# A change to a kernel

A Trainium2 kernel in raw Bass. Each change is traced through the code before it is run; then its result is given, and at the end why.

## The inputs

From the reference program:

~~~python
kernel_name = 'mk_adj_preln_d1_adj_r2_d31cf9'
_drawn_inputs = setup_inputs
def setup_inputs(seed: int=0):
    np.random.seed(seed)
    _w = jnp.asarray
    def _rec_inputs():
        import jax
        import jax.numpy as jnp
        _gk = jax.random.key(seed)
        x = 7.22e-05 + 1 * jax.random.normal(jax.random.fold_in(_gk, 1), (32, 256, 512), jnp.float32)
        _w = (1.0 + jnp.arange(256, dtype=jnp.float32)) ** (-0.5)
        _w = _w / _w.mean()
        _pij = jnp.clip(0.03125 * _w[:, None] * _w[None, :], 0.0, 1.0)
        _a = jax.random.uniform(jax.random.fold_in(_gk, 2), (32, 256, 256)) < _pij
        _a = jnp.logical_or(_a, jnp.swapaxes(_a, -1, -2))
        _a = jnp.logical_or(_a, jnp.eye(256, dtype=bool))
        _af = _a.astype(jnp.float32)
        _af = _af * jax.random.uniform(jax.random.fold_in(_gk, 3), (32, 256, 256), jnp.float32, 0.05, 4.42607)
        adj = _af
        return (x, adj)
    x, adj = _rec_inputs()
    def _L0_gnn_setup():
        import jax, jax.numpy as jnp
        import numpy as np
        NUM_HEADS = 16
        key = jax.random.key(seed)
        ks = jax.random.split(key, 7)
        B, N, D = (16, 256, 512)
        return {'x': jax.random.normal(ks[0], (B, N, D), dtype=jnp.float32), 'spatial_encoding': jax.random.normal(ks[1], (B, N, N), dtype=jnp.float32), 'edge_encoding': jax.random.normal(ks[2], (B, N, N), dtype=jnp.float32), 'Wq': jax.random.normal(ks[3], (D, D), dtype=jnp.float32) * D ** (-0.5), 'Wk': jax.random.normal(ks[4], (D, D), dtype=jnp.float32) * D ** (-0.5), 'Wv': jax.random.normal(ks[5], (D, D), dtype=jnp.float32) * D ** (-0.5), 'Wo': jax.random.normal(ks[6], (D, D), dtype=jnp.float32) * D ** (-0.5)}
    _L0_gnn_all = _L0_gnn_setup()
    _L0_gnn_in = {k: v for k, v in _L0_gnn_all.items() if k in ('Wq', 'Wk', 'Wv', 'Wo')}
    del _L0_gnn_all
    return {'x': x, 'adj': adj, 'L0_gnn_Wq': _L0_gnn_in['Wq'], 'L0_gnn_Wk': _L0_gnn_in['Wk'], 'L0_gnn_Wv': _L0_gnn_in['Wv'], 'L0_gnn_Wo': _L0_gnn_in['Wo']}
def setup_inputs(seed=0):
    import zlib
    import numpy as np
    out = dict(_drawn_inputs(seed))
    spreads = {}
    factors = {'L0_gnn_Wq': 2.92, 'L0_gnn_Wk': 2.868}
    for name, (base, spread) in spreads.items():
        noise = np.random.default_rng([zlib.crc32(name.encode()), seed]).standard_normal(out[name].shape)
        drawn = base * np.exp(spread * noise) if base else spread * noise
        out[name] = jnp.asarray(drawn.astype(out[name].dtype))
    for name, factor in factors.items():
        out[name] = (out[name] * factor).astype(out[name].dtype)
    return out
~~~

## The kernel

This version passes the check below. Parts that the changes do not touch are left out, as marked.

~~~python
from contextlib import ExitStack
import concourse.bass as bass
from concourse import mybir
ALU = mybir.AluOpType
ACT = mybir.ActivationFunctionType
AX_X = mybir.AxisListType.X
F32 = mybir.dt.float32
F32R = mybir.dt.float32r
F16 = mybir.dt.float16
I32 = mybir.dt.int32
P = 128
HEADS = 16
EPS = 1e-5
GREATEST = 3.4e38
EXPONENT = 0x7F800000
LEAST_SCALE = 2.0 ** -100
W_TOP, H_TOP = 2.0 ** 14, 2.0 ** 9
PRODUCTS = {"qk": 24, "v": 12, "y": 12, "h": 4, "o": 4}
JOBS = {
    0: [("qk", 3, 0, 0, 12)],
    1: [("qk", 3, 0, 12, 24), ("v", 2, 0, 0, 2)],
    2: [("v", 2, 0, 2, 12), ("v", 3, 0, 0, 3)],
    3: [("v", 3, 0, 3, 12), ("o", 1, -1, 0, 4)],
    4: [("h", 0, 1, 0, 4), ("y", 0, -1, 0, 6)],
    5: [("y", 0, -1, 6, 9), ("h", 1, 1, 0, 4), ("y", 0, -1, 9, 12)],
    6: [("qk", 0, 1, 0, 12)],
    7: [("qk", 0, 1, 12, 24)],
    8: [("qk", 1, 1, 0, 12)],
    9: [("qk", 1, 1, 12, 24)],
    10: [("qk", 2, 1, 0, 12)],
    11: [("qk", 2, 1, 12, 24)],
    12: [("y", 1, -1, 0, 6)],
    13: [("y", 1, -1, 6, 12), ("o", 0, 0, 0, 4)],
    14: [("v", 0, 1, 0, 12)],
    15: [("v", 1, 1, 0, 12)],
}
ORDER = [j[:2] for hh in range(HEADS) for j in JOBS[hh] if j[3] == 0]
BANK = {job: i % 2 for i, job in enumerate(ORDER)}
LAST_JOBS = {15: [("y", 0, 0, 0, 6), ("y", 1, 0, 0, 6)]}
PER_BATCH = {"h": 2, "qk": 4, "v": 4, "o": 2, "y": 2}
AHEAD = 3
SCORE_BANK = [hh % 3 for hh in range(HEADS - 1)] + [1]
def bank_before(hh):
    return next(n for n in range(1, HEADS) if SCORE_BANK[hh - n] == SCORE_BANK[hh])
def jobs_at(hh, first, last):
    here = [j for j in JOBS[hh] if not (first and j[2] < 0) and not (last and j[2] > 0)]
    return here + (LAST_JOBS.get(hh, []) if last else [])
def ended_before(hh, first, last):
    if hh:
        return [j[:3] for j in jobs_at(hh - 1, first, last)
                if j[4] == PRODUCTS[j[0]]]
    return [(kind, n, d - 1) for kind, n, d, _, end in JOBS[HEADS - 1]
            if end == PRODUCTS[kind] and not (first and d < 1)]
def attention_block(nc, x, adj, wq, wk, wv, wo_t, out):
    B, N, D = x.shape
    NT = N // P
    KT = D // P
    HD = D // HEADS
    G = P // HD
    HALF = D // 2
    HH = HEADS // 2
    VW = 2 * HD + 2
    ONES, LOW = HD, HD + 1
    FREE = 3 * HD
    PAIRS = HEADS // 2
    UNTOP = 1.0 / (W_TOP * H_TOP)
    HALF_SCALE = 0.5 * float(D) ** -0.5
    STACKED = 16 * 3
    assert NT == 2 and KT == 4 and G == 4 and HD == 32
    x_d = x.rearrange("b (t p) d -> b p t d", p=P)
    adj_d = adj.rearrange("b (t p) m -> b p t m", p=P)
    out_d = out.rearrange("b (t p) d -> b p t d", p=P)
    with ExitStack() as ctx:
        def sb(name, shape, dt=F32):
            return ctx.enter_context(nc.sbuf_tensor(name, shape, dt))
        def psum(name):
            return ctx.enter_context(nc.psum_tensor(name, [P, 512], F32))
        def sem(name):
            return ctx.enter_context(nc.semaphore(name))
        WQ, WK, WV = range(3)
# ... lines 81 to 84 left out
        TURNS = [(WQ, 0), (WK, 0), (WV, 0), (WV, 1), (WQ, 1), (WK, 1)]
        x_in = sb("x_in", [P, NT, D])
        x_res = sb("x_res", [P, NT, D])
# ... lines 88 to 94 left out
        adj_in = sb("adj_in", [P, NT, N])
        adj_now = sb("adj_now", [P, NT, N])
        minus = [sb(f"minus{i}", [P, 2, NT, N]) for i in range(2)]
        BOUND = N // 4
        bounds = sb("bounds", [P, 4, 2 * NT, BOUND + 1])
        fold1 = [sb(f"fold1_{i}", [P, 2 * NT, N // 2]) for i in range(2)]
        some = [sb(f"some{i}", [P, 2 * NT]) for i in range(2)]
        factor = [sb(f"factor{i}", [P, 2 * NT]) for i in range(2)]
        o_raw = [sb(f"o_raw{i}", [P, 2 * NT, VW - 1]) for i in range(2)]
        probs = [sb(f"probs{i}", [P, NT, N]) for i in range(2)]
        pT_hi = [sb(f"pT_hi{i}", [P, NT, N], F16) for i in range(4)]
        pT_lo = [sb(f"pT_lo{i}", [P, NT, N], F16) for i in range(4)]
        o = sb("o", [P, NT, D])
        oT_hi = sb("oT_hi", [P, KT, N], F32R)
        oT_lo = sb("oT_lo", [P, KT, N], F32R)
        w_scale = sb("w_scale", [P, 3, 3, KT])
        EXTENT, SCALE, UNSCALE = range(3)
# ... lines 112 to 117 left out
        minus_half = sb("minus_half", [P, NT])
        rstd = sb("rstd", [P, NT])
        ident = sb("ident", [P, P])
        s_ps = [psum(f"s_ps{i}") for i in range(3)]
        pT_ps = [psum(f"pT_ps{i}") for i in range(2)]
        o_ps = psum("o_ps")
        o_sums = o_ps[:, :].rearrange("p (q c) -> p q c", c=P)
        job_ps = [psum(f"job_ps{i}") for i in range(2)] + [s_ps[0]]
        turn_ps = [pT_ps, s_ps[0:2], [s_ps[2], o_ps]]
        w_loaded = [[sem(f"w_loaded{i}_{half}") for half in range(2)] for i in range(3)]
        wo_loaded = [sem(f"wo_loaded{half}") for half in range(2)]
        w_extent, w_scales = sem("w_extent"), sem("w_scales")
        w_scaled, w_turned = sem("w_scaled"), sem("w_turned")
        w_high, w_split = sem("w_high"), sem("w_split")
# ... lines 132 to 134 left out
        x_loaded, adj_loaded, res_loaded = sem("x_loaded"), sem("adj_loaded"), sem("res_loaded")
        adj_copied = sem("adj_copied")
# ... lines 137 to 142 left out
        o_scaled = sem("o_scaled")
        stacked = [sem(f"stacked{j}") for j in range(G)]
        scores_ready, shifted, exp_done = sem("scores_ready"), sem("shifted"), sem("exp_done")
        pT_ready, pT_high, pT_split = sem("pT_ready"), sem("pT_high"), sem("pT_split")
        pv_done, folded1 = sem("pv_done"), sem("folded1")
        folded2 = sem("folded2")
        some_ready, rcp_ready = sem("some_ready"), sem("rcp_ready")
# ... lines 150 to 155 left out
        def settled(engine, name):
            engine.sem_inc(went_on[name], 1)
        def weight_waits(engine, i, half):
            engine.wait_ge(w_split, TURNS.index((i, half)) + 1)
        def bank(kind, n, b):
            if isinstance(b, int) and (kind, n, b) == ("h", 1, 0):
                return 1 - BANK[kind, n]
            if isinstance(b, int) and (kind, n, b) == ("o", 1, B - 1):
                return 2
            return BANK[kind, n]
        def count(kind, n, b):
            return b * PER_BATCH[kind] + (n + 1)
        def head_no(b, hh):
            return b * HEADS + hh
        def stack_count(half, b):
            return b * (2 * STACKED) + STACKED * (half + 1)
        @block.sync
        def _(sp):
            def stack(half, b, first):
                sp.wait_ge(taken["qk"], count("qk", 2 * half + 1, b))
                settled(sp, "sp")
                if not first:
                    sp.wait_ge(scores_ready, head_no(b, 0) + (HH * (half + 1) - HEADS))
                    settled(sp, "sp")
                for j in range(G):
                    for r, pair in enumerate((slice(1, 3), slice(0, 3, 2), slice(1, 4, 2))):
                        sp.dma_start(qk_stack[HD * r:HD * (r + 1), half, j, :, :, :].bitcast(F32),
                                     qk_parts[HD * j:HD * (j + 1), half, pair, :, :].bitcast(F32)
                                     ).then_inc(stacked[j], 16)
            def load_tokens(b):
                sp.wait_ge(h_ready, b)
                settled(sp, "sp")
                sp.dma_start(x_in[:, :, :], x_d[b]).then_inc(x_loaded, 16)
# ... lines 189 to 194 left out
            for half in range(2):
                sp.dma_start(wo_in[half][:, :, :],
                             wo_t.rearrange("(k p) n -> p k n", p=P)[:, 2 * half:2 * half + 2, :]
                             ).then_inc(wo_loaded[half], 16)
            sp.dma_start(x_res[:, :, :], x_d[0]).then_inc(res_loaded, 16)
            load_tokens(1)
            stack(0, 0, True)
            def body(b, first, last):
                if not last:
                    sp.wait_ge(adj_copied, b + 1)
                    settled(sp, "sp")
                    sp.dma_start(adj_in[:, :, :], adj_d[b + 1]).then_inc(adj_loaded, 16)
                stack(1, b, first)
                if not (last or isinstance(b, int) and b + 2 == B):
                    load_tokens(b + 2)
                if not first:
                    store(b - 1, 0)
                if not last:
                    stack(0, b + 1, False)
                if not first:
                    store(b - 1, 1)
                    sp.dma_start(x_res[:, :, :], x_d[b]).then_inc(res_loaded, 16)
            def store(b, t):
                sp.wait_ge(y_ready, b * NT + (t + 1))
                settled(sp, "sp")
                sp.dma_start(out_d[b, :, t, :], y[:, t, :]).then_inc(stored[t], 16)
            body(0, True, False)
            with sp.Fori(1, B - 2) as b:
# ... lines 223 to 230 left out
        def _(pe):
# ... lines 232 to 288 left out
            def scores(b, hh, early=False):
                if hh % HH < G:
                    pe.wait_ge(stacked[hh % G], stack_count(hh // HH, b))
                if not early:
                    pe.wait_ge(shifted, head_no(b, hh) + (1 - bank_before(hh)))
                stack = qk_stack[:, hh // HH, hh % G, :, hh % HH // G, :]
                for t in range(NT):
                    end = nc.tensor.matmul(s_ps[SCORE_BANK[hh]][:, t * N:(t + 1) * N], stack[:, 0, t * P:(t + 1) * P],
                                           stack[:, 1, :], start=True, stop=True)
                end.then_inc(scores_ready, 1)
            def transpose_probs(b, hh, early):
                pe.wait_ge(exp_done, head_no(b, hh) + 1)
                if not early:
                    pe.wait_ge(pT_split, head_no(b, hh) - 1)
                for m in range(NT):
                    for t in range(NT):
                        end = nc.tensor.transpose(pT_ps[hh % 2][:, m * N + t * P:m * N + (t + 1) * P],
                                                  probs[hh % 2][:, t, m * P:(m + 1) * P], ident[:, :])
                end.then_inc(pT_ready, 1)
            def values(b, hh, early):
                if hh % HH == 0:
                    pe.wait_ge(taken["v"], count("v", 2 * (hh // HH) + 1, b))
                if hh % 2 == 0 and not early:
                    pe.wait_ge(factor_ready, b * PAIRS + hh // 2)
                pe.wait_ge(pT_split, head_no(b, hh) + 1)
                for t in range(NT):
                    q = (hh % 2) * NT + t
                    ps = o_ps[:, q * P:(q + 1) * P]
                    for m in range(NT):
                        hi = pT_hi[hh % 4][:, m, t * P:(t + 1) * P]
                        lo = pT_lo[hh % 4][:, m, t * P:(t + 1) * P]
                        v = v_parts[:, m, hh, :]
                        nc.tensor.matmul(ps[:, 0:LOW + HD], hi, v[:, 0:LOW + HD], start=m == 0, stop=False)
                        end = nc.tensor.matmul(ps[:, 0:HD + 1], lo, v[:, 0:HD + 1], start=False, stop=m == NT - 1)
                end.then_inc(pv_done, 1)
            def turn(i, half):
                at = TURNS.index((i, half))
                pe.wait_ge(w_scaled, at + 1)
                if at >= 3:
                    pe.wait_ge(w_split, at - 2)
                for k in range(KT):
                    for t in range(2):
                        col = (k % 2) * HALF + t * P
                        end = nc.tensor.transpose(turn_ps[at % 3][k // 2][:, col:col + P],
                                                  w_in[i][:, 2 * half + t, k * P:(k + 1) * P], ident[:, :])
                end.then_inc(w_turned, 1)
            pe.wait_ge(constants, 3)
            for n in range(2):
                job("h", n, 0, 0, 4, 0)
# ... lines 338 to 347 left out
            turn(WK, 1)
            weight_waits(pe, WV, 0)
            job("v", 0, 0, 0, 12, 0)
            weight_waits(pe, WK, 1)
            for hh in range(AHEAD):
                scores(0, hh, True)
            job("qk", 2, 0, 0, 24, 0)
            job("v", 1, 0, 0, 12, 0)
            def body(b, first, last):
                for hh in range(HEADS):
                    transpose_probs(b, hh, first and hh < 2)
                    if hh + AHEAD < HEADS:
                        scores(b, hh + AHEAD)
                    elif not last:
                        scores(b + 1, hh + AHEAD - HEADS)
                    for was in range(hh - 2, hh) if hh % 2 == 0 else ():
                        if was >= 0:
                            values(b, was, first and was < 2)
                        elif not first:
# ... lines 367 to 371 left out
            body(0, True, False)
            pe.wait_ge(wo_split, 2)
            with pe.Fori(1, B - 1) as b:
                body(b, False, False)
            body(B - 1, False, True)
            for hh in range(HEADS - 2, HEADS):
                values(B - 1, hh, False)
            job("o", 1, -1, 0, 4, B)
            for n in range(NT):
                job("y", n, -1, 6, 12, B)
        @block.scalar
        def _(act):
# ... lines 384 to 389 left out
            def high_weight(i, half):
                at = TURNS.index((i, half))
                act.wait_ge(w_turned, at + 1)
                for j in range(2):
                    end = nc.scalar.activation(w_hi[i][:, 2 * j:2 * j + 2, half * HALF:(half + 1) * HALF],
                                               turn_ps[at % 3][j][:, :].rearrange("p (k n) -> p k n", k=2), ACT.Copy)
                end.then_inc(w_high, 1)
            def high_out_weight(half):
                act.wait_ge(o_scaled, half + 1)
                nc.scalar.activation(wo_hi[:, 2 * half:2 * half + 2, :], wo_in[half][:, :, :],
                                     ACT.Copy).then_inc(wo_high, 1)
# ... lines 401 to 425 left out
            def copy_outputs(b, pair, early):
                act.wait_ge(pv_done, head_no(b, 2 * pair + 2))
                if not early:
                    act.wait_ge(o_ready, b * PAIRS + (pair - 1))
                nc.scalar.activation(o_raw[pair % 2][:, :, :],
                                     o_ps[:, :].rearrange("p (q c) -> p q c", c=P)[:, :, 0:LOW + HD],
                                     ACT.Copy).then_inc(o_copied, 1)
            def exponentials(b, hh, early):
                act.wait_ge(shifted, head_no(b, hh) + 1)
                if not early:
                    act.wait_ge(pT_ready, head_no(b, hh) - 1)
                for t in range(NT):
                    end = nc.scalar.activation(probs[hh % 2][:, t, :], minus[hh // 2 % 2][:, hh % 2, t, :], ACT.Exp,
                                               bias=bounds[:, hh // 2 % 4, 2 * (hh % 2) + t, BOUND:BOUND + 1],
                                               scale=-1.0)
                end.then_inc(exp_done, 1)
            def high_probs(b, hh, early):
                act.wait_ge(pT_ready, head_no(b, hh) + 1)
                if not early:
                    act.wait_ge(pv_done, head_no(b, hh) - 3)
                nc.scalar.activation(pT_hi[hh % 4][:, :, :], pT_ps[hh % 2][:, :].rearrange("p (m n) -> p m n", m=NT),
                                     ACT.Copy).then_inc(pT_high, 1)
            def copy_adj(b):
                act.wait_ge(adj_loaded, (b + 1) * 16)
                if not (isinstance(b, int) and b == 0):
                    act.wait_ge(shifted, head_no(b, 0))
                nc.scalar.activation(adj_now[:, :, :], adj_in[:, :, :], ACT.Copy).then_inc(adj_copied, 1)
            scale_weight(WQ, 0)
# ... lines 454 to 476 left out
            def body(b, first, last):
                for hh in range(HEADS):
                    if hh % 2:
                        if hh > 1:
                            copy_outputs(b, hh // 2 - 1, first and hh < 7)
                        elif not first:
                            copy_outputs(b - 1, PAIRS - 1, False)
                    if hh + 1 < HEADS:
                        exponentials(b, hh + 1, first and hh + 1 < 2)
                    elif not last:
                        exponentials(b + 1, 0, False)
                    for kind, n, d in ended_before(hh, first, last):
                        take(kind, n, b + d, first and (kind, d) in (("v", 0), ("qk", 0)))
                    if hh == HEADS - 3 and not last:
                        copy_adj(b + 1)
                    high_probs(b, hh, first and hh < 4)
            body(0, True, False)
            with act.Fori(1, B - 1) as b:
                body(b, False, False)
            body(B - 1, False, True)
            copy_outputs(B - 1, PAIRS - 1, False)
            take("o", 1, B - 1)
            for n in range(NT):
                take("y", n, B - 1)
        @block.vector
        def _(dve):
            def moments_of(b):
                dve.wait_ge(x_loaded, (b + 1) * 16)
                for t in range(NT):
                    end = nc.vector.bn_stats(stats[:, t, :], x_in[:, t, :])
                end.then_inc(stats_done, 1)
                dve.wait_ge(stats_done, b + 1)
                settled(dve, "dve")
                for t in range(NT):
                    end = nc.vector.bn_aggr(mean_var[:, t, :], stats[:, t, :])
                end.then_inc(moments, 1)
            def weight_scales(i, half):
                part = slice(2 * half, 2 * half + 2)
                at = 3 * TURNS.index((i, half))
                dve.wait_ge(w_loaded[i][half], 16)
                nc.vector.tensor_reduce(w_scale[:, i, EXTENT, part], w_in[i][:, part, :], AX_X, ALU.max,
                                        apply_absolute_value=True).then_inc(w_extent, 1)
                dve.wait_ge(w_extent, at + 1)
                nc.vector.tensor_scalar(w_scale[:, i, EXTENT, part], w_scale[:, i, EXTENT, part], LEAST_SCALE,
                                        1.0 / W_TOP, ALU.max, ALU.mult).then_inc(w_extent, 1)
                dve.wait_ge(w_extent, at + 2)
                nc.vector.tensor_scalar(w_scale[:, i, SCALE, part].bitcast(I32),
                                        w_scale[:, i, EXTENT, part].bitcast(I32),
                                        EXPONENT, None, ALU.bitwise_and).then_inc(w_extent, 1)
                dve.wait_ge(w_extent, at + 3)
                nc.vector.reciprocal(w_scale[:, i, UNSCALE, part], w_scale[:, i, SCALE, part]).then_inc(w_scales, 1)
# ... lines 528 to 533 left out
            def low_weight(i, half):
                at = TURNS.index((i, half))
                dve.wait_ge(w_high, at + 1)
                for j in range(2):
                    cols = slice(half * HALF, (half + 1) * HALF)
                    end = nc.vector.tensor_tensor(
                        w_lo[i][:, 2 * j:2 * j + 2, cols],
                        turn_ps[at % 3][j][:, :].rearrange("p (k n) -> p k n", k=2),
                        w_hi[i][:, 2 * j:2 * j + 2, cols], ALU.subtract)
                end.then_inc(w_split, 1)
            def take(kind, n, b):
                if kind == "y":
                    return
# ... lines 547 to 569 left out
            def shift(b, hh, early):
                pair = hh // 2
                if hh % 2 == 0 and not early:
                    dve.wait_ge(folded1, b * PAIRS + (pair - 1))
                    dve.wait_ge(exp_done, head_no(b, hh) - 2)
                if hh == 0:
                    dve.wait_ge(adj_copied, b + 1)
                dve.wait_ge(scores_ready, head_no(b, hh) + 1)
                settled(dve, "dve")
                for t in range(NT):
                    end = nc.vector.tensor_tensor_reduce(
                        out=minus[pair % 2][:, hh % 2, t, :], in0=s_ps[SCORE_BANK[hh]][:, t * N:(t + 1) * N],
                        in1=adj_now[:, t, :], scale=-2.0, scalar=GREATEST, op0=ALU.add, op1=ALU.min,
                        accum_out=bounds[:, pair % 4, 2 * (hh % 2) + t, BOUND:BOUND + 1])
                end.then_inc(shifted, 1)
            def low_probs(b, hh, early):
                dve.wait_ge(pT_high, head_no(b, hh) + 1)
                nc.vector.tensor_tensor(pT_lo[hh % 4][:, :, :], pT_ps[hh % 2][:, :].rearrange("p (m n) -> p m n", m=NT),
                                        pT_hi[hh % 4][:, :, :], ALU.subtract).then_inc(pT_split, 1)
            def any_nonzero(b, pair):
                dve.wait_ge(folded2, b * PAIRS + (pair + 1))
                nc.vector.tensor_reduce(some[pair % 2][:, :], bounds[:, pair % 4, :, :], AX_X, ALU.max,
                                        apply_absolute_value=True).then_inc(some_ready, 1)
                dve.wait_ge(o_copied, b * PAIRS + (pair + 1))
                nc.vector.reciprocal(o_sums[:, :, FREE], o_sums[:, :, ONES]).then_inc(rcp_ready, 1)
            def factors(b, pair, early):
                dve.wait_ge(some_ready, b * PAIRS + (pair + 1))
                dve.wait_ge(rcp_ready, b * PAIRS + (pair + 1))
                if not early:
                    dve.wait_ge(o_ready, b * PAIRS + (pair - 1))
                nc.vector.scalar_tensor_tensor(factor[pair % 2][:, :], some[pair % 2][:, :], 0.0,
                                               o_sums[:, :, FREE], ALU.not_equal, ALU.mult).then_inc(factor_ready, 1)
# ... lines 602 to 611 left out
            weight_scales(WV, 1)
            for n in range(2):
                take("qk", n, 0)
            low_weight(WV, 0)
            low_weight(WV, 1)
            weight_scales(WQ, 1)
            weight_scales(WK, 1)
# ... lines 619 to 623 left out
            take("qk", 2, 0)
            for hh in range(2):
                shift(0, hh, True)
            def body(b, first, last):
                for hh in range(HEADS):
                    if hh + 2 < HEADS:
                        shift(b, hh + 2, first and hh + 2 < 4)
                    elif not last:
                        shift(b + 1, hh + 2 - HEADS, False)
                    pair = None
                    if hh % 2 and not (first and hh == 1):
                        pair = (b, hh // 2 - 1) if hh > 1 else (b - 1, PAIRS - 1)
                        any_nonzero(*pair)
                    for kind, n, d in ended_before(hh, first, last):
                        take(kind, n, b + d)
                    if pair:
                        factors(*pair, first and hh < 6)
                    low_probs(b, hh, first and hh < 2)
                    if not last and hh == 0:
                        moments_of(b + 1)
            body(0, True, False)
            with dve.Fori(1, B - 1) as b:
                body(b, False, False)
            body(B - 1, False, True)
            any_nonzero(B - 1, PAIRS - 1)
            factors(B - 1, PAIRS - 1, False)
            take("o", 1, B - 1)
        @block.gpsimd
        def _(pool):
# ... lines 653 to 676 left out
            def divide(b, pair):
                pool.wait_ge(factor_ready, b * PAIRS + (pair + 1))
                nc.gpsimd.tensor_tensor(o_raw[pair % 2][:, :, 0:HD], o_raw[pair % 2][:, :, 0:HD],
                                        o_raw[pair % 2][:, :, LOW:LOW + HD], ALU.add).then_inc(o_added, 1)
                pool.wait_ge(o_added, b * PAIRS + (pair + 1))
                col = 2 * pair * HD
                nc.gpsimd.tensor_tensor(
                    o[:, :, col:col + 2 * HD].rearrange("p t (h d) -> p h t d", h=2),
                    o_raw[pair % 2][:, :, 0:HD].rearrange("p (h t) d -> p h t d", h=2),
                    factor[pair % 2][:, :].rearrange("p (h t) -> p h t", h=2).unsqueeze(3).to_broadcast([P, 2, NT, HD]),
                    ALU.mult).then_inc(o_ready, 1)
            def residual(b, t):
                if t == 0:
                    pool.wait_ge(res_loaded, (b + 1) * 16)
                pool.wait_ge(taken["y"], count("y", t, b))
                nc.gpsimd.tensor_tensor(y[:, t, :], y[:, t, :], x_res[:, t, :], ALU.add).then_inc(y_ready, 1)
            def fold(b, pair, early):
                src = minus[pair % 2][:, :, :, :].rearrange("p h t n -> p (h t) n")
                f1, f2 = fold1[pair % 2], bounds[:, pair % 4, :, 0:BOUND]
                pool.wait_ge(shifted, head_no(b, 2 * pair + 2))
                nc.gpsimd.tensor_tensor(f1[:, :, :], src[:, :, 0:N // 2], src[:, :, N // 2:N],
                                        ALU.add).then_inc(folded1, 1)
                pool.wait_ge(folded1, b * PAIRS + (pair + 1))
                if not early:
                    pool.wait_ge(some_ready, b * PAIRS + (pair - 1))
                nc.gpsimd.tensor_tensor(f2, f1[:, :, 0:N // 4], f1[:, :, N // 4:N // 2],
                                        ALU.add).then_inc(folded2, 1)
            def low_out_weight(half):
                pool.wait_ge(wo_high, half + 1)
                nc.gpsimd.tensor_tensor(wo_lo[:, 2 * half:2 * half + 2, :], wo_in[half][:, :, :],
                                        wo_hi[:, 2 * half:2 * half + 2, :].bitcast(F32),
                                        ALU.subtract).then_inc(wo_split, 1)
# ... lines 709 to 717 left out
            for half in range(2):
                low_out_weight(half)
            pool.wait_ge(wo_split, 2)
            fold(0, 0, True)
            def body(b, first, last):
                for hh in range(HEADS):
                    if hh % 2 == 1:
                        if hh + 2 < HEADS:
                            fold(b, hh // 2 + 1, first and hh // 2 + 1 < 2)
                        elif not last:
                            fold(b + 1, 0, False)
                        if hh > 1:
                            divide(b, hh // 2 - 1)
                        elif not first:
                            divide(b - 1, PAIRS - 1)
                    if not last and hh == 1:
                        normalise(b + 1, False)
                    for kind, n, d in ended_before(hh, first, last):
                        if kind == "y":
                            residual(b + d, n)
            body(0, True, False)
            with pool.Fori(1, B - 1) as b:
                body(b, False, False)
            body(B - 1, False, True)
            divide(B - 1, PAIRS - 1)
            for t in range(NT):
                residual(B - 1, t)
_OUT = (32, 256, 512)
def kernel(x, adj, L0_gnn_Wq, L0_gnn_Wk, L0_gnn_Wv, L0_gnn_Wo):
# ... lines 747 to 759 left out
    args = [nc.dram_tensor(name, a.shape, mybir.dt.from_np(a.dtype), kind="ExternalInput").ap()
            for name, a in laid_out.items()]
    out = nc.dram_tensor("out", _OUT, mybir.dt.float32, kind="ExternalOutput").ap()
# ... lines 763 to 766 left out
~~~

## The check

Each version is built for the chip and then run in the instruction-level simulator with its race detector on. The run must end, and the outputs must be finite and agree with the reference within bounds. A version can fail by a data race, a semaphore race, a deadlock, NaN or inf, wrong values, a read of memory that it has not written, or a refusal by the build. The simulator fills memory that was never written with NaN and refuses most reads of bytes that still belong to an earlier tile. The race detector takes semaphore waits and drains, with what follows from them, as order. Queue order serves between TensorE's matmuls and transposes, except in the row-tile case below; on another engine it does not order a compute instruction's write after an earlier compute instruction's read, whatever the distance. It also counts as data races, when nothing orders them, two engines on one PSUM bank and 32-partition quadrant, reads included; two matmuls from different row tiles of one tiling mode into one bank and quadrant; and two Pool instructions in which different Q7 cores both read or both write the same 16 partitions, the cores being counted from each operand's start partition. A wait on an engine's compute instruction covers its earlier compute instructions. Most reads of SBUF or PSUM bytes last written under another tensor's name are refused, padding included.

## Change 1, to the kernel above

~~~diff
--- before.py
+++ after.py
@@ -17,40 +17,40 @@
 W_TOP, H_TOP = 2.0 ** 14, 2.0 ** 9
 PRODUCTS = {"qk": 24, "v": 12, "y": 12, "h": 4, "o": 4}
 JOBS = {
-    0: [("qk", 3, 0, 0, 12)],
-    1: [("qk", 3, 0, 12, 24), ("v", 2, 0, 0, 2)],
+    0: [("qk", 3, 0, 0, 13)],
+    1: [("qk", 3, 0, 13, 24), ("v", 2, 0, 0, 2)],
     2: [("v", 2, 0, 2, 12), ("v", 3, 0, 0, 3)],
-    3: [("v", 3, 0, 3, 12), ("o", 1, -1, 0, 4)],
-    4: [("h", 0, 1, 0, 4), ("y", 0, -1, 0, 6)],
-    5: [("y", 0, -1, 6, 9), ("h", 1, 1, 0, 4), ("y", 0, -1, 9, 12)],
-    6: [("qk", 0, 1, 0, 12)],
-    7: [("qk", 0, 1, 12, 24)],
-    8: [("qk", 1, 1, 0, 12)],
-    9: [("qk", 1, 1, 12, 24)],
-    10: [("qk", 2, 1, 0, 12)],
-    11: [("qk", 2, 1, 12, 24)],
-    12: [("y", 1, -1, 0, 6)],
-    13: [("y", 1, -1, 6, 12), ("o", 0, 0, 0, 4)],
-    14: [("v", 0, 1, 0, 12)],
-    15: [("v", 1, 1, 0, 12)],
+    3: [("v", 3, 0, 3, 12), ("y", 0, -1, 0, 2)],
+    4: [("h", 0, 1, 0, 4), ("y", 0, -1, 2, 6)],
+    5: [("h", 1, 1, 0, 4), ("qk", 0, 1, 0, 6)],
+    6: [("qk", 0, 1, 6, 16), ("o", 1, -1, 0, 4)],
+    7: [("qk", 0, 1, 16, 24), ("qk", 1, 1, 0, 6)],
+    8: [("qk", 1, 1, 6, 18)],
+    9: [("qk", 1, 1, 18, 24), ("qk", 2, 1, 0, 8)],
+    10: [("qk", 2, 1, 8, 22)],
+    11: [("qk", 2, 1, 22, 24), ("y", 0, -1, 6, 11)],
+    12: [("y", 0, -1, 11, 12), ("y", 1, -1, 0, 5)],
+    13: [("y", 1, -1, 5, 12)],
+    14: [("o", 0, 0, 0, 4), ("v", 0, 1, 0, 10)],
+    15: [("v", 0, 1, 10, 12), ("v", 1, 1, 0, 12)],
 }
-ORDER = [j[:2] for hh in range(HEADS) for j in JOBS[hh] if j[3] == 0]
-BANK = {job: i % 2 for i, job in enumerate(ORDER)}
+BANK = {("qk", 3): 0, ("v", 2): 1, ("v", 3): 2, ("y", 0): 0, ("h", 0): 1, ("h", 1): 2, ("qk", 0): 1, ("o", 1): 2,
+        ("qk", 1): 2, ("qk", 2): 1, ("y", 1): 2, ("o", 0): 0, ("v", 0): 1, ("v", 1): 2}
 LAST_JOBS = {15: [("y", 0, 0, 0, 6), ("y", 1, 0, 0, 6)]}
+TAKEN_AT_ONCE = [("h", 0), ("h", 1)]
 PER_BATCH = {"h": 2, "qk": 4, "v": 4, "o": 2, "y": 2}
 AHEAD = 3
-SCORE_BANK = [hh % 3 for hh in range(HEADS - 1)] + [1]
-def bank_before(hh):
-    return next(n for n in range(1, HEADS) if SCORE_BANK[hh - n] == SCORE_BANK[hh])
 def jobs_at(hh, first, last):
     here = [j for j in JOBS[hh] if not (first and j[2] < 0) and not (last and j[2] > 0)]
     return here + (LAST_JOBS.get(hh, []) if last else [])
 def ended_before(hh, first, last):
     if hh:
         return [j[:3] for j in jobs_at(hh - 1, first, last)
-                if j[4] == PRODUCTS[j[0]]]
+                if j[4] == PRODUCTS[j[0]] and j[:2] not in TAKEN_AT_ONCE]
     return [(kind, n, d - 1) for kind, n, d, _, end in JOBS[HEADS - 1]
-            if end == PRODUCTS[kind] and not (first and d < 1)]
+            if end == PRODUCTS[kind] and not (first and (d < 1 or (kind, n) == ("v", 0)))]
+def ended_in(hh, first, last):
+    return [j[:3] for j in jobs_at(hh, first, last) if j[:2] in TAKEN_AT_ONCE]
 def attention_block(nc, x, adj, wq, wk, wv, wo_t, out):
     B, N, D = x.shape
     NT = N // P
@@ -101,9 +101,8 @@
         some = [sb(f"some{i}", [P, 2 * NT]) for i in range(2)]
         factor = [sb(f"factor{i}", [P, 2 * NT]) for i in range(2)]
         o_raw = [sb(f"o_raw{i}", [P, 2 * NT, VW - 1]) for i in range(2)]
-        probs = [sb(f"probs{i}", [P, NT, N]) for i in range(2)]
-        pT_hi = [sb(f"pT_hi{i}", [P, NT, N], F16) for i in range(4)]
-        pT_lo = [sb(f"pT_lo{i}", [P, NT, N], F16) for i in range(4)]
+        p_parts = [sb(f"p_parts{i}", [P, 2, NT, N], F16) for i in range(4)]
+        pT = [sb(f"pT{i}", [P, 2 * NT * NT, P], F16) for i in range(4)]
         o = sb("o", [P, NT, D])
         oT_hi = sb("oT_hi", [P, KT, N], F32R)
         oT_lo = sb("oT_lo", [P, KT, N], F32R)
@@ -118,12 +117,12 @@
         minus_half = sb("minus_half", [P, NT])
         rstd = sb("rstd", [P, NT])
         ident = sb("ident", [P, P])
-        s_ps = [psum(f"s_ps{i}") for i in range(3)]
-        pT_ps = [psum(f"pT_ps{i}") for i in range(2)]
+        s_ps = [psum(f"s_ps{i}") for i in range(2)]
+        probs = [psum(f"probs{i}") for i in range(2)]
         o_ps = psum("o_ps")
         o_sums = o_ps[:, :].rearrange("p (q c) -> p q c", c=P)
-        job_ps = [psum(f"job_ps{i}") for i in range(2)] + [s_ps[0]]
-        turn_ps = [pT_ps, s_ps[0:2], [s_ps[2], o_ps]]
+        job_ps = [psum(f"job_ps{i}") for i in range(3)]
+        turn_ps = [probs, s_ps]
         w_loaded = [[sem(f"w_loaded{i}_{half}") for half in range(2)] for i in range(3)]
         wo_loaded = [sem(f"wo_loaded{half}") for half in range(2)]
         w_extent, w_scales = sem("w_extent"), sem("w_scales")
@@ -143,7 +142,7 @@
         o_scaled = sem("o_scaled")
         stacked = [sem(f"stacked{j}") for j in range(G)]
         scores_ready, shifted, exp_done = sem("scores_ready"), sem("shifted"), sem("exp_done")
-        pT_ready, pT_high, pT_split = sem("pT_ready"), sem("pT_high"), sem("pT_split")
+        p_high, p_split, p_turned = sem("p_high"), sem("p_split"), sem("p_turned")
         pv_done, folded1 = sem("pv_done"), sem("folded1")
         folded2 = sem("folded2")
         some_ready, rcp_ready = sem("some_ready"), sem("rcp_ready")
@@ -158,10 +157,8 @@
         def weight_waits(engine, i, half):
             engine.wait_ge(w_split, TURNS.index((i, half)) + 1)
         def bank(kind, n, b):
-            if isinstance(b, int) and (kind, n, b) == ("h", 1, 0):
-                return 1 - BANK[kind, n]
             if isinstance(b, int) and (kind, n, b) == ("o", 1, B - 1):
-                return 2
+                return 1
             return BANK[kind, n]
         def count(kind, n, b):
             return b * PER_BATCH[kind] + (n + 1)
@@ -199,21 +196,33 @@
             sp.dma_start(x_res[:, :, :], x_d[0]).then_inc(res_loaded, 16)
             load_tokens(1)
             stack(0, 0, True)
+            def turn_probs(b, hh, early):
+                sp.wait_ge(p_split, head_no(b, hh) + 1)
+                settled(sp, "sp")
+                if not early:
+                    sp.wait_ge(pv_done, head_no(b, hh) - 3)
+                    settled(sp, "sp")
+                sp.dma_start_transpose(pT[hh % 4][:, :, :],
+                                       p_parts[hh % 4][:, :, :, :].rearrange("p a t n -> p (a t n)")
+                                       ).then_inc(p_turned, 16)
             def body(b, first, last):
-                if not last:
-                    sp.wait_ge(adj_copied, b + 1)
-                    settled(sp, "sp")
-                    sp.dma_start(adj_in[:, :, :], adj_d[b + 1]).then_inc(adj_loaded, 16)
-                stack(1, b, first)
-                if not (last or isinstance(b, int) and b + 2 == B):
-                    load_tokens(b + 2)
-                if not first:
-                    store(b - 1, 0)
-                if not last:
-                    stack(0, b + 1, False)
-                if not first:
-                    store(b - 1, 1)
-                    sp.dma_start(x_res[:, :, :], x_d[b]).then_inc(res_loaded, 16)
+                for hh in range(HEADS):
+                    turn_probs(b, hh, first and hh < 4)
+                    if hh == 0 and not last:
+                        sp.wait_ge(adj_copied, b + 1)
+                        settled(sp, "sp")
+                        sp.dma_start(adj_in[:, :, :], adj_d[b + 1]).then_inc(adj_loaded, 16)
+                        if not (isinstance(b, int) and b + 2 == B):
+                            load_tokens(b + 2)
+                    if hh == 1:
+                        stack(1, b, first)
+                    if hh == 9 and not last:
+                        stack(0, b + 1, False)
+                    if hh == 14 and not first:
+                        store(b - 1, 0)
+                    if hh == 15 and not first:
+                        store(b - 1, 1)
+                        sp.dma_start(x_res[:, :, :], x_d[b]).then_inc(res_loaded, 16)
             def store(b, t):
                 sp.wait_ge(y_ready, b * NT + (t + 1))
                 settled(sp, "sp")
@@ -290,33 +299,23 @@
                 if hh % HH < G:
                     pe.wait_ge(stacked[hh % G], stack_count(hh // HH, b))
                 if not early:
-                    pe.wait_ge(shifted, head_no(b, hh) + (1 - bank_before(hh)))
+                    pe.wait_ge(shifted, head_no(b, hh) - 1)
                 stack = qk_stack[:, hh // HH, hh % G, :, hh % HH // G, :]
                 for t in range(NT):
-                    end = nc.tensor.matmul(s_ps[SCORE_BANK[hh]][:, t * N:(t + 1) * N], stack[:, 0, t * P:(t + 1) * P],
+                    end = nc.tensor.matmul(s_ps[hh % 2][:, t * N:(t + 1) * N], stack[:, 0, t * P:(t + 1) * P],
                                            stack[:, 1, :], start=True, stop=True)
                 end.then_inc(scores_ready, 1)
-            def transpose_probs(b, hh, early):
-                pe.wait_ge(exp_done, head_no(b, hh) + 1)
-                if not early:
-                    pe.wait_ge(pT_split, head_no(b, hh) - 1)
-                for m in range(NT):
-                    for t in range(NT):
-                        end = nc.tensor.transpose(pT_ps[hh % 2][:, m * N + t * P:m * N + (t + 1) * P],
-                                                  probs[hh % 2][:, t, m * P:(m + 1) * P], ident[:, :])
-                end.then_inc(pT_ready, 1)
             def values(b, hh, early):
                 if hh % HH == 0:
                     pe.wait_ge(taken["v"], count("v", 2 * (hh // HH) + 1, b))
                 if hh % 2 == 0 and not early:
                     pe.wait_ge(factor_ready, b * PAIRS + hh // 2)
-                pe.wait_ge(pT_split, head_no(b, hh) + 1)
+                pe.wait_ge(p_turned, (head_no(b, hh) + 1) * 16)
                 for t in range(NT):
                     q = (hh % 2) * NT + t
                     ps = o_ps[:, q * P:(q + 1) * P]
                     for m in range(NT):
-                        hi = pT_hi[hh % 4][:, m, t * P:(t + 1) * P]
-                        lo = pT_lo[hh % 4][:, m, t * P:(t + 1) * P]
+                        hi, lo = (pT[hh % 4][:, (part * NT + t) * NT + m, :] for part in range(2))
                         v = v_parts[:, m, hh, :]
                         nc.tensor.matmul(ps[:, 0:LOW + HD], hi, v[:, 0:LOW + HD], start=m == 0, stop=False)
                         end = nc.tensor.matmul(ps[:, 0:HD + 1], lo, v[:, 0:HD + 1], start=False, stop=m == NT - 1)
@@ -324,12 +323,12 @@
             def turn(i, half):
                 at = TURNS.index((i, half))
                 pe.wait_ge(w_scaled, at + 1)
-                if at >= 3:
-                    pe.wait_ge(w_split, at - 2)
+                if at >= 2:
+                    pe.wait_ge(w_split, at - 1)
                 for k in range(KT):
                     for t in range(2):
                         col = (k % 2) * HALF + t * P
-                        end = nc.tensor.transpose(turn_ps[at % 3][k // 2][:, col:col + P],
+                        end = nc.tensor.transpose(turn_ps[at % 2][k // 2][:, col:col + P],
                                                   w_in[i][:, 2 * half + t, k * P:(k + 1) * P], ident[:, :])
                 end.then_inc(w_turned, 1)
             pe.wait_ge(constants, 3)
@@ -349,18 +348,18 @@
             weight_waits(pe, WV, 0)
             job("v", 0, 0, 0, 12, 0)
             weight_waits(pe, WK, 1)
-            for hh in range(AHEAD):
+            for hh in range(2):
                 scores(0, hh, True)
             job("qk", 2, 0, 0, 24, 0)
             job("v", 1, 0, 0, 12, 0)
+            scores(0, 2)
             def body(b, first, last):
                 for hh in range(HEADS):
-                    transpose_probs(b, hh, first and hh < 2)
                     if hh + AHEAD < HEADS:
                         scores(b, hh + AHEAD)
                     elif not last:
                         scores(b + 1, hh + AHEAD - HEADS)
-                    for was in range(hh - 2, hh) if hh % 2 == 0 else ():
+                    for was in range(hh - 4, hh - 2) if hh % 2 == 0 else ():
                         if was >= 0:
                             values(b, was, first and was < 2)
                         elif not first:
@@ -374,7 +373,7 @@
             with pe.Fori(1, B - 1) as b:
                 body(b, False, False)
             body(B - 1, False, True)
-            for hh in range(HEADS - 2, HEADS):
+            for hh in range(HEADS - 4, HEADS):
                 values(B - 1, hh, False)
             job("o", 1, -1, 0, 4, B)
             for n in range(NT):
@@ -392,7 +391,7 @@
                 act.wait_ge(w_turned, at + 1)
                 for j in range(2):
                     end = nc.scalar.activation(w_hi[i][:, 2 * j:2 * j + 2, half * HALF:(half + 1) * HALF],
-                                               turn_ps[at % 3][j][:, :].rearrange("p (k n) -> p k n", k=2), ACT.Copy)
+                                               turn_ps[at % 2][j][:, :].rearrange("p (k n) -> p k n", k=2), ACT.Copy)
                 end.then_inc(w_high, 1)
             def high_out_weight(half):
                 act.wait_ge(o_scaled, half + 1)
@@ -433,18 +432,18 @@
             def exponentials(b, hh, early):
                 act.wait_ge(shifted, head_no(b, hh) + 1)
                 if not early:
-                    act.wait_ge(pT_ready, head_no(b, hh) - 1)
+                    act.wait_ge(p_split, head_no(b, hh) - 1)
                 for t in range(NT):
-                    end = nc.scalar.activation(probs[hh % 2][:, t, :], minus[hh // 2 % 2][:, hh % 2, t, :], ACT.Exp,
+                    end = nc.scalar.activation(probs[hh % 2][:, t * N:(t + 1) * N], minus[hh // 2 % 2][:, hh % 2, t, :], ACT.Exp,
                                                bias=bounds[:, hh // 2 % 4, 2 * (hh % 2) + t, BOUND:BOUND + 1],
                                                scale=-1.0)
                 end.then_inc(exp_done, 1)
             def high_probs(b, hh, early):
-                act.wait_ge(pT_ready, head_no(b, hh) + 1)
+                act.wait_ge(exp_done, head_no(b, hh) + 1)
                 if not early:
-                    act.wait_ge(pv_done, head_no(b, hh) - 3)
-                nc.scalar.activation(pT_hi[hh % 4][:, :, :], pT_ps[hh % 2][:, :].rearrange("p (m n) -> p m n", m=NT),
-                                     ACT.Copy).then_inc(pT_high, 1)
+                    act.wait_ge(p_turned, (head_no(b, hh) - 3) * 16)
+                nc.scalar.activation(p_parts[hh % 4][:, 0, :, :], probs[hh % 2][:, :].rearrange("p (t n) -> p t n", t=NT),
+                                     ACT.Copy).then_inc(p_high, 1)
             def copy_adj(b):
                 act.wait_ge(adj_loaded, (b + 1) * 16)
                 if not (isinstance(b, int) and b == 0):
@@ -477,10 +476,10 @@
             def body(b, first, last):
                 for hh in range(HEADS):
                     if hh % 2:
-                        if hh > 1:
-                            copy_outputs(b, hh // 2 - 1, first and hh < 7)
+                        if hh > 3:
+                            copy_outputs(b, hh // 2 - 2, first and hh < 9)
                         elif not first:
-                            copy_outputs(b - 1, PAIRS - 1, False)
+                            copy_outputs(b - 1, PAIRS + hh // 2 - 2, False)
                     if hh + 1 < HEADS:
                         exponentials(b, hh + 1, first and hh + 1 < 2)
                     elif not last:
@@ -490,11 +489,14 @@
                     if hh == HEADS - 3 and not last:
                         copy_adj(b + 1)
                     high_probs(b, hh, first and hh < 4)
+                    for kind, n, d in ended_in(hh, first, last):
+                        take(kind, n, b + d)
             body(0, True, False)
             with act.Fori(1, B - 1) as b:
                 body(b, False, False)
             body(B - 1, False, True)
-            copy_outputs(B - 1, PAIRS - 1, False)
+            for pair in range(PAIRS - 2, PAIRS):
+                copy_outputs(B - 1, pair, False)
             take("o", 1, B - 1)
             for n in range(NT):
                 take("y", n, B - 1)
@@ -538,7 +540,7 @@
                     cols = slice(half * HALF, (half + 1) * HALF)
                     end = nc.vector.tensor_tensor(
                         w_lo[i][:, 2 * j:2 * j + 2, cols],
-                        turn_ps[at % 3][j][:, :].rearrange("p (k n) -> p k n", k=2),
+                        turn_ps[at % 2][j][:, :].rearrange("p (k n) -> p k n", k=2),
                         w_hi[i][:, 2 * j:2 * j + 2, cols], ALU.subtract)
                 end.then_inc(w_split, 1)
             def take(kind, n, b):
@@ -578,14 +580,14 @@
                 settled(dve, "dve")
                 for t in range(NT):
                     end = nc.vector.tensor_tensor_reduce(
-                        out=minus[pair % 2][:, hh % 2, t, :], in0=s_ps[SCORE_BANK[hh]][:, t * N:(t + 1) * N],
+                        out=minus[pair % 2][:, hh % 2, t, :], in0=s_ps[hh % 2][:, t * N:(t + 1) * N],
                         in1=adj_now[:, t, :], scale=-2.0, scalar=GREATEST, op0=ALU.add, op1=ALU.min,
                         accum_out=bounds[:, pair % 4, 2 * (hh % 2) + t, BOUND:BOUND + 1])
                 end.then_inc(shifted, 1)
-            def low_probs(b, hh, early):
-                dve.wait_ge(pT_high, head_no(b, hh) + 1)
-                nc.vector.tensor_tensor(pT_lo[hh % 4][:, :, :], pT_ps[hh % 2][:, :].rearrange("p (m n) -> p m n", m=NT),
-                                        pT_hi[hh % 4][:, :, :], ALU.subtract).then_inc(pT_split, 1)
+            def low_probs(b, hh):
+                dve.wait_ge(p_high, head_no(b, hh) + 1)
+                nc.vector.tensor_tensor(p_parts[hh % 4][:, 1, :, :], probs[hh % 2][:, :].rearrange("p (t n) -> p t n", t=NT),
+                                        p_parts[hh % 4][:, 0, :, :], ALU.subtract).then_inc(p_split, 1)
             def any_nonzero(b, pair):
                 dve.wait_ge(folded2, b * PAIRS + (pair + 1))
                 nc.vector.tensor_reduce(some[pair % 2][:, :], bounds[:, pair % 4, :, :], AX_X, ALU.max,
@@ -612,6 +614,7 @@
             weight_scales(WV, 1)
             for n in range(2):
                 take("qk", n, 0)
+            moments_of(1)
             low_weight(WV, 0)
             low_weight(WV, 1)
             weight_scales(WQ, 1)
@@ -624,29 +627,33 @@
             take("qk", 2, 0)
             for hh in range(2):
                 shift(0, hh, True)
-            def body(b, first, last):
+            def body(b, first, nearly, last):
                 for hh in range(HEADS):
                     if hh + 2 < HEADS:
                         shift(b, hh + 2, first and hh + 2 < 4)
                     elif not last:
                         shift(b + 1, hh + 2 - HEADS, False)
                     pair = None
-                    if hh % 2 and not (first and hh == 1):
-                        pair = (b, hh // 2 - 1) if hh > 1 else (b - 1, PAIRS - 1)
+                    if hh % 2 and not (first and hh < 4):
+                        pair = (b, hh // 2 - 2) if hh > 3 else (b - 1, PAIRS + hh // 2 - 2)
                         any_nonzero(*pair)
                     for kind, n, d in ended_before(hh, first, last):
                         take(kind, n, b + d)
                     if pair:
-                        factors(*pair, first and hh < 6)
-                    low_probs(b, hh, first and hh < 2)
-                    if not last and hh == 0:
-                        moments_of(b + 1)
-            body(0, True, False)
-            with dve.Fori(1, B - 1) as b:
-                body(b, False, False)
-            body(B - 1, False, True)
-            any_nonzero(B - 1, PAIRS - 1)
-            factors(B - 1, PAIRS - 1, False)
+                        factors(*pair, first and hh < 9)
+                    low_probs(b, hh)
+                    for kind, n, d in ended_in(hh, first, last):
+                        take(kind, n, b + d)
+                    if not (last or nearly) and hh == 6:
+                        moments_of(b + 2)
+            body(0, True, False, False)
+            with dve.Fori(1, B - 2) as b:
+                body(b, False, False, False)
+            body(B - 2, False, True, False)
+            body(B - 1, False, False, True)
+            for pair in range(PAIRS - 2, PAIRS):
+                any_nonzero(B - 1, pair)
+                factors(B - 1, pair, False)
             take("o", 1, B - 1)
         @block.gpsimd
         def _(pool):
@@ -698,7 +705,7 @@
                                         ALU.add).then_inc(folded1, 1)
                 pool.wait_ge(folded1, b * PAIRS + (pair + 1))
                 if not early:
-                    pool.wait_ge(some_ready, b * PAIRS + (pair - 1))
+                    pool.wait_ge(some_ready, b * PAIRS + (pair - 3))
                 nc.gpsimd.tensor_tensor(f2, f1[:, :, 0:N // 4], f1[:, :, N // 4:N // 2],
                                         ALU.add).then_inc(folded2, 1)
             def low_out_weight(half):
@@ -718,28 +725,31 @@
             for half in range(2):
                 low_out_weight(half)
             pool.wait_ge(wo_split, 2)
+            normalise(1, False)
             fold(0, 0, True)
-            def body(b, first, last):
+            def body(b, first, nearly, last):
                 for hh in range(HEADS):
                     if hh % 2 == 1:
                         if hh + 2 < HEADS:
-                            fold(b, hh // 2 + 1, first and hh // 2 + 1 < 2)
+                            fold(b, hh // 2 + 1, first and hh // 2 + 1 < 4)
                         elif not last:
                             fold(b + 1, 0, False)
-                        if hh > 1:
-                            divide(b, hh // 2 - 1)
+                        if hh > 3:
+                            divide(b, hh // 2 - 2)
                         elif not first:
-                            divide(b - 1, PAIRS - 1)
-                    if not last and hh == 1:
-                        normalise(b + 1, False)
+                            divide(b - 1, PAIRS + hh // 2 - 2)
+                    if not (last or nearly) and hh == 7:
+                        normalise(b + 2, False)
                     for kind, n, d in ended_before(hh, first, last):
                         if kind == "y":
                             residual(b + d, n)
-            body(0, True, False)
-            with pool.Fori(1, B - 1) as b:
-                body(b, False, False)
-            body(B - 1, False, True)
-            divide(B - 1, PAIRS - 1)
+            body(0, True, False, False)
+            with pool.Fori(1, B - 2) as b:
+                body(b, False, False, False)
+            body(B - 2, False, True, False)
+            body(B - 1, False, False, True)
+            for pair in range(PAIRS - 2, PAIRS):
+                divide(B - 1, pair)
             for t in range(NT):
                 residual(B - 1, t)
 _OUT = (32, 256, 512)
~~~

### Trace

1. The diff, in order.
 - The `JOBS` splits move. `BANK` becomes a table over banks 0 to 2, `ORDER`, `SCORE_BANK` and `bank_before` go, and `TAKEN_AT_ONCE`/`ended_in` take `h` jobs in their own step.
 - SBUF: `probs`, `pT_hi`, `pT_lo` are replaced by four `p_parts` [P,2,2,256] F16 and four `pT` [P,8,128] F16.
 - PSUM: two `s_ps`, two `probs`, `o_ps`, three `job_ps`. `turn_ps` has two pairs.
 - Semaphores: `p_high`, `p_split` and `p_turned` replace the `pT_*` ones.
 - sync: `turn_probs` issues one DMA transpose per head, and loads and stacks move to fixed steps.
 - PE: `transpose_probs` goes, `values` runs four heads behind, and `scores` alternates two banks.
 - ACT, DVE, Pool: outputs run two pairs behind, and moments and `normalise` run one batch earlier. `fold` waits `some_ready` at `pair - 3`.

2. Space. PSUM has 2+2+1+3 = 8 banks, exactly the 8 available. SBUF per partition: old 2·2048 + 8·1024 = 12288 bytes; new 4·2048 + 4·2048 = 16384. The growth is 4 KiB; left-out allocations prevent a total.

3. Does the transpose layout fit? Source column is `a*512 + t*256 + m*128 + p`, so its 128-column block is (a·2+t)·2+m. The PE reads `(part * NT + t) * NT + m`, the same number. Keys lie on partitions and queries on columns, as lhsT needs. F16 is two bytes, 128 partitions is a multiple of 16, the destination is SBUF and sync is HWDGE, so the operands are legal by the Trainium skill's DMA transpose constraints.

4. Do the PSUM `probs` banks collide? `exponentials(hh)` writes bank hh%2 after `p_split >= hh-1`, so `low_probs(hh-2)` is finished. `high_probs` waits `exp_done >= hh+1`, and `low_probs` waits `p_high >= hh+1`. All writes are fp32. Turn 4 used these banks; DVE's `low_weight` precedes `shift(0,0)`, whose increment ACT awaits. No overlap of two engines remains.

5. Score banks. `scores(hh)` waits `shifted >= hh-1`, covering `shift(hh-2)`. Head 2 waits for 1 and head 16 for 15. Turn 5 in `s_ps` is closed by `weight_waits(pe, WK, 1)`.

6. Bounds and folds. Fold of pair p overwrites `bounds[p%4]`, read by `any_nonzero(p-4)`; `some_ready >= p-3` covers it. For pairs 0 to 3 it is early. DVE's own rewrite, `shift` of head 2(q+4) at step 2q+6, follows `factors(q)` at step 2q+5, which waits `some_ready >= q+1`. `fold1` of pair p is guarded by the earlier `folded1` wait, as its target came after the f2 of pair p-2.

7. Output lag. Pair 0 is copied at step 5, pair 1 at 7, pair 2 at 9, where `first and hh < 9` ends. Steps 1 and 3 take pairs 6 and 7 of the previous batch. The tail does 6 and 7. Head pair 0,1 runs on PE at step 4; pair 14,15 runs at step 2 of the next batch. `take("v",2)` then runs at step 3, after the product of step 2, which follows those `values` in PE order provided the left-out job loop follows `values`.

8. Deadlock? sync at step 1 awaits `taken["qk"]` for qk 3, taken at step 2, after transpose 1 was issued; PE step 2 needs transposes 14 and 15 of the previous batch only. Sync step 9 awaits qk 1, taken at step 10, needing no transpose beyond 7 on PE. Sync step 14 awaits a residual of step 13. `load_tokens(b+2)` at step 0 needs `h_ready >= b+2`, given by `normalise(b+1)` one batch earlier. No cycle appears in the printed lines.

9. Moments. `moments_of(b+2)` overwrites `mean_var` after `x_loaded >= (b+3)*16`; that load waited for `normalise(b+1)`. The last uses are guarded by `nearly`. `begin`, `product`, `take` and `normalise` are partly left out, so their bank waits stay unjudged.

10. The new DMA semaphore. `turn_probs(hh)` waits `p_split >= hh+1`, and for hh >= 4 `pv_done >= hh-3`, then issues with `.then_inc(p_turned, 16)`. Does anything finish transpose hh before hh+1 is issued?
 - Head 0: issued after `p_split >= 1`.
 - Head 1: issued after `p_split >= 2`. `low_probs(0,1)` needs `p_high >= 2`; `high_probs(0,1)` is early and has no `p_turned` wait. So transpose 0 may be in flight.
 - Heads 2 and 3: the same, so four can be open.
 - Head 4: `pv_done >= 1` means `values(0)` ran, after `p_turned >= 16`. Transposes 1, 2, 3 may still be open.
 - Head 20: `pv_done >= 17` settles heads up to 16; 17 to 19 may be open beside it.

11. Who waits on it? `values(0,0)` waits `p_turned >= 16` while transposes 0 to 3 can all be adding to the semaphore. `high_probs(4)` waits `p_turned >= 16` too, and `values(0,1)` waits 32. Each DMA posts up to 16 separate increments, one per participating SDMA engine. The Trainium skill's page on DMA says that completion is not FIFO per issuing engine, and that with two DMAs in flight on one semaphore the earlier threshold can be met by the later DMA's increments. Being on one sync queue does not help.

12. Does another wait save it? `settled(sp, "sp")` follows the waits on `p_split` and `pv_done`, neither of which covers transpose hh-1. Sync never waits on `p_turned`. The stack DMAs differ: their three increments per `stacked[j]` are awaited as a full sum, and the next stack waits for `taken["qk"]`, which comes after the PE's waits for that sum; stores use one semaphore per `t`. Here the threshold names one transpose out of up to four. Nothing closes the question.

13. Ranking. The mixed increments on `p_turned` exist from the first heads. The consequent unordered reads of `pT` and overwrites of `p_parts` are data races derived from the same wait, so the semaphore fault should be met first. Wrong values would need unlucky timing. The expected result is a semaphore race on `p_turned`; the remaining doubt is whether the detector treats transposes of one queue as ordered.

Verdict before the run: it fails with a semaphore race (chance of passing: 24 in 100).

### Result

The version failed with a semaphore race.

~~~text
SemaphoreRace: PE (I-892) waits for semaphore $153 p_turned >= 16, which can be met by SP (I-82) (incremented it to 16) and also by SP (I-91) (incremented it to 32): on hardware the wait may pass after either.
~~~

## Trying a fix

Steps 10 to 12 found this: PE I-892 is `values(0, 0)` waiting for `p_turned >= 16`, and SP I-82 and I-91 are the transposes of heads 0 and 1, both possibly open. Each of four `p_parts`/`pT` slots needs its own semaphore, for both waits.

~~~diff
--- before.py
+++ after.py
@@ -143,5 +143,6 @@
         stacked = [sem(f"stacked{j}") for j in range(G)]
         scores_ready, shifted, exp_done = sem("scores_ready"), sem("shifted"), sem("exp_done")
-        p_high, p_split, p_turned = sem("p_high"), sem("p_split"), sem("p_turned")
+        p_high, p_split = sem("p_high"), sem("p_split")
+        p_turned = [sem(f"p_turned{i}") for i in range(4)]
         pv_done, folded1 = sem("pv_done"), sem("folded1")
         folded2 = sem("folded2")
@@ -205,5 +206,5 @@
                 sp.dma_start_transpose(pT[hh % 4][:, :, :],
                                        p_parts[hh % 4][:, :, :, :].rearrange("p a t n -> p (a t n)")
-                                       ).then_inc(p_turned, 16)
+                                       ).then_inc(p_turned[hh % 4], 16)
             def body(b, first, last):
                 for hh in range(HEADS):
@@ -311,5 +312,5 @@
                 if hh % 2 == 0 and not early:
                     pe.wait_ge(factor_ready, b * PAIRS + hh // 2)
-                pe.wait_ge(p_turned, (head_no(b, hh) + 1) * 16)
+                pe.wait_ge(p_turned[hh % 4], (b * (HEADS // 4) + (hh // 4 + 1)) * 16)
                 for t in range(NT):
                     q = (hh % 2) * NT + t
@@ -442,5 +443,5 @@
                 act.wait_ge(exp_done, head_no(b, hh) + 1)
                 if not early:
-                    act.wait_ge(p_turned, (head_no(b, hh) - 3) * 16)
+                    act.wait_ge(p_turned[hh % 4], (b * (HEADS // 4) + hh // 4) * 16)
                 nc.scalar.activation(p_parts[hh % 4][:, 0, :, :], probs[hh % 2][:, :].rearrange("p (t n) -> p t n", t=NT),
                                      ACT.Copy).then_inc(p_high, 1)
~~~

Transpose n+4 now adds to the semaphore of transpose n only after `pv_done` shows that `values(n)` passed its wait; `high_probs(n+4)` waits before `p_split` allows that transpose. Sixteen heads make four counts per slot and batch, so the loop arithmetic stays exact. Three more semaphores are needed. The larger risk is a second fault in the likely job waits of the left-out lines, or in the shifted schedule, which the first failure hid. Chance of passing: 68 in 100.

The patched version passed the check.

The run confirms the cause and shows no further fault in the checked build; the patched version was not run on a chip. It cures the fault: each slot's next increment follows the waits for the one before. It adds no wait and keeps up to four transposes open, so no overlap is given up, only three semaphores. The second fault feared in the forecast, a guess at left-out lines, did not show. No other printed place needs mending.

## Why change 1 failed

A threshold on a shared semaphore names one DMA only if the increments of every later DMA are ordered after the wait, or after the increments that the wait counts. The checker applies this rule, and the Trainium skill's DMA page states the same hazard. Before the change these lines had no DMA: PE transposed `probs`, and `pT_ready` rose by 1 per head as the matrix engine finished in order.

A chip could be harmed: PE may read unfinished `pT`, or ACT may overwrite `p_parts` still being read.

The trace in hindsight. The trace's prediction was right, and steps 10 to 12 decided it. The doubt in step 13, whether transposes of one queue count as ordered, is settled for their increments on one semaphore: the checker does not order those. The data races that step 13 derives from the same wait were not reported for the patched version. The left-out `begin`, `product`, `take` and `normalise` of step 9 stay unjudged by the trace, as does the order assumed in step 7; step 4 relies on a `low_weight` call for turn 4 that is not printed. The pass shows that the check finds no fault there.

To carry over. When a change moves per-head work onto DMAs counted by one semaphore, check for each wait that every increment it does not count is ordered after the wait or after the increments it counts. Several DMAs may be open together if the wait counts all of them. Otherwise add the missing order, or give each in-flight slot its own semaphore, recount the thresholds per slot, and see that a slot's next DMA keeps to the same rule.
